# A change to a kernel

A Trainium2 kernel in raw Bass. Each change is traced through the code before it is run; then its result is given, and at the end why.

## The kernel

This version passes the check below. Parts that the changes do not touch are left out, as marked.

~~~python
from contextlib import ExitStack
import numpy as np
import concourse.bass as bass
from concourse import mybir
ALU = mybir.AluOpType
ACT = mybir.ActivationFunctionType
AX = mybir.AxisListType
F32 = mybir.dt.float32
F16 = mybir.dt.float16
I32 = mybir.dt.int32
P = 128
B, N, D = 2, 1024, 256
L = 154
H, DK = 16, 64
# ... lines 15 to 19 left out
KC = D // P
STEPS = N // P
# ... lines 22 to 35 left out
WALL = W1T * D + KC * F
W_STEPS = 6
WSLICE = WALL // W_STEPS
WS = 16.0
OUT = 1.0 / (WS * WS)
XS = 1.0 / DK ** 0.5
FS = 32.0
# ... lines 43 to 49 left out
def shift(i, s, d):
    return i + (s + d) // 2, (s + d) % 2
def peeled(i, n):
    return isinstance(i, int) and i == n
def last_tile(i, s):
    return peeled(i, STEPS - 1) and s == 1
def exists(i):
    return not isinstance(i, int) or 0 <= i < STEPS
def wait(eng, sem, value):
    if not isinstance(value, int) or value > 0:
        eng.wait_ge(sem, value)
# ... lines 61 to 65 left out
def xattn_ffn_kernel(nc, x, ctx_in, proj_q, bias_q, proj_k, bias_k, proj_v, bias_v, w_out,
                     w_gate, w_up, w_down, out):
    with ExitStack() as ctx:
        def sb(name, shape, dt):
            return ctx.enter_context(nc.sbuf_tensor(name, shape, dt))
        def sem(name):
            return ctx.enter_context(nc.semaphore(name))
        xs = sb("xs", [P, B, STEPS, D], F32)
        wq_h = sb("wq_h", [P, KC, H * DK], F16)
        wq_l = sb("wq_l", [P, KC, H * DK], F16)
        kT_h = sb("kT_h", [P, B, PAIRS, L], F16)
        kT_l = sb("kT_l", [P, B, PAIRS, L], F16)
        v_h = sb("v_h", [P, B, H * DK], F16)
        v_l = sb("v_l", [P, B, H * DK], F16)
        vl_h = sb("vl_h", [P, B, QUADS, 4, DK], F16)
        vl_l = sb("vl_l", [P, B, QUADS, 4, DK], F16)
        pT = sb("pT", [P, 2, 2, CHUNKS, 2 * P], F16)
        wot_h = sb("wot_h", [P, PAIRS, D], F16)
        wot_l = sb("wot_l", [P, PAIRS, D], F16)
        wffn = sb("wffn", [P, WALL], F32)
        ident = sb("ident", [P, P], F32)
        ident_y = sb("ident_y", [P, P], F32)
        ones = sb("ones", [1, P], F16)
        biasT = sb("biasT", [P, 2 * PAIRS], F32)
# ... lines 90 to 97 stand in the diff
        below = sb("below", [P, 1], F32)
        unused = sb("unused", [P, 2], F32)
        bias_rows = sb("bias_rows", [2 * PAIRS, P], F32)
        RAW = H * KC * DK
        arena = sb("arena", [P, 6 * RAW], F32)
        A2 = KC * W1 + FC * D + 2 * FP_ + 2 * FP_ + F + 6 * D
        arena2 = sb("arena2", [P, A2], F32)
        a2 = arena2[:, :]
        raw = {"q": arena[:, 0:RAW], "k": arena[:, RAW:2 * RAW], "v": a2[:, 0:RAW], "o": a2[:, RAW:2 * RAW]}
        def halves(part, n):
            return (part.bitcast(F16)[:, j * n:(j + 1) * n] for j in range(2))
        wk_h, wk_l = (v.rearrange("p (c n) -> p c n", c=KC) for v in halves(arena[:, 4 * RAW:5 * RAW], RAW))
        wv_h, wv_l = (v.rearrange("p (c n) -> p c n", c=KC) for v in halves(a2[:, 2 * RAW:3 * RAW], RAW))
        CT0 = 3 * RAW
        cT_h, cT_l = (v.rearrange("p (c n) -> p c n", c=KC) for v in halves(a2[:, CT0:CT0 + KC * B * L], KC * B * L))
        ROWS0 = CT0 + KC * B * L
        ctx_rows = a2[0:L // 2, ROWS0:ROWS0 + 2 * B * D].rearrange("p (j d) -> p j d", j=2 * B)
        assert ROWS0 + 2 * B * D <= A2
# ... lines 116 to 118 left out
        q_h, q_l = (raw["q"].bitcast(F16)[:, j * RAW:(j + 1) * RAW]
                    .rearrange("p (a t) -> p a t", a=PAIRS) for j in range(2))
        prob = arena[:, RAW:RAW + 2 * SC].rearrange("p (s n) -> p s n", s=2)
        REST0 = RAW + 2 * SC
        rests = arena[:, REST0:REST0 + 2 * H * RESTP].rearrange("p (s h n) -> p s h n", s=2, h=H)
        assert REST0 + 2 * H * RESTP <= 4 * RAW
        hidT_h, hidT_l = (v.rearrange("p (a n) -> p a n", a=PAIRS) for v in halves(arena[:, 4 * RAW:5 * RAW], RAW))
        QT0 = 5 * RAW
        assert QT0 + 2 * WSLICE <= 6 * RAW
        xn = arena[:, QT0 + 2 * WSLICE:QT0 + 2 * WSLICE + 2 * D].rearrange("p (s d) -> p s d", s=2)
        assert QT0 + 2 * WSLICE + 2 * D <= 6 * RAW
        wtmp = [arena[:, QT0 + j * WSLICE:QT0 + (j + 1) * WSLICE] for j in range(2)]
        cursor = [0]
        def take(n):
            cursor[0] += n
            assert cursor[0] <= A2
            return a2[:, cursor[0] - n:cursor[0]]
        w1_h, w1_l = (take(KC * W1 // 2).bitcast(F16).rearrange("p (c n) -> p c n", c=KC) for _ in range(2))
        wdT = take(FC * D).bitcast(F16).rearrange("p (c n) -> p c n", c=FC)
        hq = take(2 * FP_).rearrange("p (s n) -> p s n", s=2)
        hT_h, hT_l = (take(FP_).bitcast(F16).rearrange("p (s n) -> p s n", s=2) for _ in range(2))
        silu = take(F)
        mark = [RAW]
        def over(n):
            mark[0] += n
            assert mark[0] <= 6 * RAW
            return arena[:, mark[0] - n:mark[0]]
        x_tmp = tuple(over(2 * D) for _ in range(3))
        assert mark[0] <= RAW + SC
# ... lines 148 to 155 stand in the diff
        blk_x = sb("blk_x", [P, 4, 2 * D // BLOCK], F32)
        ps = ctx.enter_context(nc.psum_tensor("ps", [P, 8, 512], F32))
        T_BANK, O_BANK, Q_BANK = 4, 6, 7
        HT_BANK, D_BANK, XT_BANK = 4, 6, 7
        RING = 6
        ld_ctx, ld_k, ld_v, ld_o = sem("ld_ctx"), sem("ld_k"), sem("ld_v"), sem("ld_o")
        ld_x0, ld_x, ld_q, ld_ffn, ld_bias = sem("ld_x0"), sem("ld_x"), sem("ld_q"), sem("ld_ffn"), sem("ld_bias")
        ident_zero, ident_ready = sem("ident_zero"), sem("ident_ready")
        ones_ready, pad_zero = sem("ones_ready"), sem("pad_zero")
        bias_ready = sem("bias_ready")
        w_scaled, w_high, w_low = sem("w_scaled"), sem("w_high"), sem("w_low")
        job_mm, job_high, job_low = sem("job_mm"), sem("job_high"), sem("job_low")
        stats_done, ln_step = sem("stats_done"), sem("ln_step")
        xn_ready, xt_mm, xt_high, xt_low = sem("xn_ready"), sem("xt_mm"), sem("xt_high"), sem("xt_low")
        q_mm, q_high, q_low = sem("q_mm"), sem("q_high"), sem("q_low")
        scored, max_done = sem("scored"), sem("max_done")
        exp_done, rinv_ready, normed = sem("exp_done"), sem("rinv_ready"), sem("normed")
        pt_mm, pt_high, pt_low = sem("pt_mm"), sem("pt_high"), sem("pt_low")
        o_mm, o_high, o_done = sem("o_mm"), sem("o_high"), sem("o_done")
        bv_scaled, bv_high, bv_low, ld_bv = sem("bv_scaled"), sem("bv_high"), sem("bv_low"), sem("ld_bv")
        wscaled, wlowered, wvalued = sem("wscaled"), sem("wlowered"), sem("wvalued")
        wmagic, wsummed, wgrid, wq_done = sem("wmagic"), sem("wsummed"), sem("wgrid"), sem("wq_done")
# ... lines 178 to 184 stand in the diff
        hq_last = sem("hq_last")
        LAST_STEPS = 6
        ht_mm, ht_high, ht_low = sem("ht_mm"), sem("ht_high"), sem("ht_low")
        down_mm, y_ready = sem("down_mm"), sem("y_ready")
        stored = [sem("stored0"), sem("stored1")]
        J_BIAS = 0
        J_CTX = 1
        J_K = J_CTX + KC
        J_END = J_K + PAIRS
        O_ORDER = [("wo", n) for n in range(PAIRS // 2)]
        O_ORDER += [("v", b, n) for b in range(B) for n in range(3)]
# ... lines 196 to 210 left out
        def ht_banks(i, s):
            n = ht_bank(i, s)
            return ps[:, n:n + 2, :].rearrange("p a n -> p (a n)")[:, 0:FP_]
        def bank_of(n):
            return n % RING
        def bank(n):
            return ps[:, bank_of(n), :]
# ... lines 218 to 221 left out
        def rows_in(i, s, g):
            if i == 0 and (s, g) == (0, 2): return 1
            return i + 2 if (s, g) == (1, 4) and exists(i + 2) else None
# ... lines 225 to 239 left out
            return i // (STEPS // B)
        def rows_of(i, s):
            n = 2 * (i % (STEPS // B)) + s
            return slice(n * P, (n + 1) * P)
        def quad_T(part, i, s, g):
            return pT[:, i % 2, part, 4 * g:4 * g + 4, s * P:(s + 1) * P]
        def of_o(job):
            kind, a, j = job
            o = ps[:, O_BANK, :]
            if kind == "v":
                return o, v_h[:, a, j * 512:(j + 1) * 512], v_l[:, a, j * 512:(j + 1) * 512]
# ... lines 251 to 256 stand in the diff
            sp.dma_start(ctx_rows, ctx_in.rearrange("b (s p) d -> p (b s) d", p=L // 2)).then_inc(ld_ctx, 16)
            for j, bias in enumerate((bias_q, bias_k)):
                sp.dma_start(bias_rows[j * PAIRS:(j + 1) * PAIRS, :],
                             bias.rearrange("o (a u) z k -> (o a) (u z k)", u=2)).then_inc(ld_bias, 16)
            def load_proj(name, w, s):
                sp.dma_start(raw[name].rearrange("p (h n) -> p h n", h=H),
                             w.rearrange("h (p c) k -> p h (c k)", c=KC)).then_inc(s, 16)
            load_proj("k", proj_k, ld_k)
            for v in range(2):
                sp.dma_start(xs[:, v, 0], x[0, rows_of(0, v)]).then_inc(ld_x0, 16)
            sp.dma_start(bv_raw, bias_v.rearrange("o h z k -> o (h z k)")).then_inc(ld_bv, 16)
# ... lines 268 to 282 left out
            def store(i):
                for s in range(B):
                    wait(sp, y_ready, 2 * i + s + 1)
# ... lines 286 to 291 left out
        def _(pe):
# ... lines 293 to 296 left out
            def free(n):
                before = [m for m in range(n) if bank_of(m) == bank_of(n)]
                if before:
                    wait(pe, job_low, before[-1] + 1)
            pe.wait_ge(ident_ready, 1)
            pe.wait_ge(ld_bias, 32)
            pe.transpose(bank(J_BIAS)[:, 0:2 * PAIRS], bias_rows[:, :],
                         ident[0:2 * PAIRS, 0:2 * PAIRS]).then_inc(job_mm, 1)
            pe.wait_ge(ld_ctx, 16)
            rows = ctx_rows.rearrange("p j (d c) -> p j c d", c=KC)
            for c in range(KC):
                for j in range(2 * B):
                    last = pe.transpose(bank(J_CTX + c)[:, j * L // 2:(j + 1) * L // 2], rows[:, j, c],
                                        ident[0:L // 2, 0:L // 2])
# ... lines 311 to 319 left out
            def next_o(job):
                wait(pe, o_done, O_AT[job])
                return ps[:, O_BANK, :]
            def turn_o(n):
# ... lines 324 to 326 left out
                for k in range(2):
                    for r in range(KC):
                        last = pe.transpose(o[:, (2 * k + r) * P:(2 * k + r + 1) * P],
                                            wo[:, r, (2 * n + k) * P:(2 * n + k + 1) * P], ident[:, :])
# ... lines 331 to 367 left out
            def project(i, part):
# ... lines 369 to 372 left out
                for s, p in todo[16 * part // 3:16 * (part + 1) // 3]:
                    last = three(ps[:, O_BANK, s * D:(s + 1) * D], hidT_h[:, p, s * P:(s + 1) * P],
                                 hidT_l[:, p, s * P:(s + 1) * P], wot_h[:, p], wot_l[:, p], p == 0, p == PAIRS - 1)
                if part == 2: last.then_inc(o_mm, 1)
            def turn_x(i):
                pe.wait_ge(xn_ready, i + 1)
                wait(pe, q_low, QUADS * i)
                v = xn.rearrange("p s (d c) -> p s c d", c=KC)
                for c in range(KC):
                    for s in range(B):
                        last = pe.transpose(ps[:, Q_BANK, (2 * c + s) * P:(2 * c + s + 1) * P], v[:, s, c], ident[:, :])
                last.then_inc(xt_mm, 1)
            def query(i, j):
# ... lines 386 to 389 left out
                else:
                    wait(pe, q_low, j - 1)
                for k in range(2):
                    p = 2 * j + k
                    for c in range(KC):
                        last = three(ps[:, q_bank(i, j), k * 256:(k + 1) * 256], wq_h[:, c, p * P:(p + 1) * P],
                                     wq_l[:, c, p * P:(p + 1) * P], xnT_h[:, c], xnT_l[:, c], c == 0, c == KC - 1)
                last.then_inc(q_mm, 1)
            def score(i, s, j):
# ... lines 399 to 401 left out
                wait(pe, exp_done, n - 1)
                for k in range(2):
                    p = 2 * j + k
                    for n, (q, kt) in enumerate(((q_h, kT_h), (q_h, kT_l), (q_l, kT_h))):
                        for u in range(2):
                            r = slice(u * DK, (u + 1) * DK)
                            last = pe.matmul(ps[:, 2 * (j % 2) + u, k * L:(k + 1) * L], q[r, p, s * P:(s + 1) * P],
                                             kt[r, batch(i), p], start=n == 0, stop=n == 2)
                last.then_inc(scored, 1)
            def turn_p(i, s, g):
                pe.wait_ge(normed, QUADS * (2 * i + s) + last_quad(g) + 1)
                wait(pe, pt_low, GROUPS * (2 * i + s) + g - 1)
                for k in range(4):
                    h = 4 * g + k
                    v = prob[:, s, h * L:h * L + P] if g < QUADS else rests[:, s, 4 * k:4 * k + 4].rearrange("p h n -> p (h n)")
                    last = pe.transpose(ps[:, T_BANK + (s + g) % 2, k * P:(k + 1) * P], v, ident[:, :])
                last.then_inc(pt_mm, 1)
            def turn_weights(jobs):
                for n in jobs:
# ... lines 421 to 426 left out
                    o = ps[:, wt_bank(n), :]
                    if kind == "w1":
                        for k in range(min(4, W1T - j0)):
                            last = pe.transpose(o[:, k * P:(k + 1) * P], w_tiles[:, j0 + k, c * P:(c + 1) * P], ident[:, :])
                    else:
                        for k in range(2):
                            m = min(P, F - (j0 + k) * P)
                            for r in range(KC):
                                last = pe.transpose(o[0:m, k * D + r * P:k * D + (r + 1) * P],
                                                    wd_tiles[:, r, (j0 + k) * P:(j0 + k) * P + m], ident[:, :])
                    last.then_inc(wt_mm, 1)
            def attention(i):
                n = i + 1
                for s in range(B):
                    ni, ns = shift(i, s, 1)
                    for g in range(GROUPS):
                        if g < QUADS and exists(ni): score(ni, ns, g)
# ... lines 444 to 446 left out
                        if not exists(ni): turn_weights(jobs_of(g))
                        if i == 0: first_o(s, g)
                        if i > 0 and (s, g) in HEADS: heads(i - 1, HEADS.index((s, g)))
                        if (s, g) in queries(i) and exists(n): query(n, queries(i).index((s, g)))
# ... lines 451 to 457 left out
                        pe.wait_ge(bv_low, 1)
                        pe.wait_ge(ones_ready, 1)
                    b, j = divmod(n - PAIRS // 2, 3)
                    values(b, j) if j < 2 else rest_values(b)
            turn_x(0)
            pe.wait_ge(w_low, 2)
            for j in range(QUADS):
                query(0, j)
            pe.wait_ge(job_low, J_END)
            for j in range(QUADS):
                score(0, 0, j)
# ... lines 469 to 482 stand in the diff
                        last = three(ps[:, m, 0:GU], xnT_h[:, c, s * P:(s + 1) * P], xnT_l[:, c, s * P:(s + 1) * P],
                                     w1_h[:, c, m * GU:(m + 1) * GU], w1_l[:, c, m * GU:(m + 1) * GU],
                                     c == 0, c == KC - 1)
                last.then_inc(gu_mm, 1)
            def turn_h(i, s):
                t = 2 * i + s
                if last_tile(i, s):
                    pe.wait_ge(hq_last, LAST_STEPS)
                else:
                    pe.wait_ge(hq_done, t + 1)
                if ht_bank(i, s) == HT_BANK:
                    wait(pe, ht_low, t - 2 if last_tile(i, s) else t)
                else:
                    pe.wait_ge(hid_ready, 2 * STEPS)
                for c in range(FC):
                    last = pe.transpose(ps[:, ht_bank(i, s) + c // 4, (c % 4) * P:(c % 4 + 1) * P],
                                        hq[:, s, c * P:(c + 1) * P], ident[:, :])
                last.then_inc(ht_mm, 1)
            def down(i, s):
# ... lines 502 to 504 left out
                wait(pe, y_ready, t)
                pe.matmul(ps[:, D_BANK, 0:D], ident_y[:, :], xs[:, s, i], start=True, stop=False)
                for c in range(FC):
                    last = three(ps[:, D_BANK, 0:D], hT_h[:, s, c * P:(c + 1) * P], hT_l[:, s, c * P:(c + 1) * P],
                                 wdT[:, c, 0:D], wdT[:, c, D:2 * D], False, c == FC - 1)
                last.then_inc(down_mm, 1)
            def ffn(i):
                for s in range(B):
                    turned, summed = shift(i, s, -TURN_LAG), shift(i, s, -DOWN_LAG)
# ... lines 514 to 519 left out
                    if not (peeled(i, 0) and s == 0) and exists(shift(i, s, 1)[0]): turn_xq(*shift(i, s, 1))
                    if peeled(i, 0): turn_weights(down_jobs(s))
                    if peeled(i, 2) and s == 0: pe.wait_ge(wt_low, len(WT_JOBS))
                    if exists(summed[0]): down(*summed)
                    if exists(turned[0]): turn_h(*turned)
# ... lines 525 to 539 left out
        def _(act):
            def split_part(name, high, scale, c):
                act.activation(heads_of(high, c), by_chunk(name)[:, c], ACT.Copy, scale=scale).then_inc(w_high, 1)
            def split_proj(name, high, scale):
                for c in range(KC):
                    split_part(name, high, scale, c)
            for c in range(KC):
                act.wait_ge(job_mm, J_CTX + c + 1)
                act.activation(cT_h[:, c], bank(J_CTX + c)[:, 0:B * L], ACT.Copy).then_inc(job_high, 1)
# ... lines 549 to 551 left out
            act.activation(bv_raw, bv_raw, ACT.Copy, scale=WS).then_inc(bv_scaled, 1)
            act.wait_ge(bv_scaled, 1)
            act.activation(bv_h, bv_raw, ACT.Copy).then_inc(bv_high, 1)
# ... lines 555 to 564 left out
            def x_high(i):
                act.wait_ge(xt_mm, i + 1)
                act.activation(xnT_h[:, :, :].rearrange("p c t -> p (c t)"), ps[:, Q_BANK, :], ACT.Copy,
                               scale=XS).then_inc(xt_high, 1)
            x_high(0)
            def o_high_part(job):
                act.wait_ge(o_mm, O_AT[job] + 1)
                if job[0] == "wo":
                    n = job[1]
                    act.activation(wot_h[:, 2 * n:2 * n + 2].rearrange("p a d -> p (a d)"), ps[:, O_BANK, :], ACT.Copy,
                                   scale=WS).then_inc(o_high, 1)
                elif job[0] == "v" and job[2] == 2:
                    for r in range(4):
                        at = slice(RESTP * r, RESTP * r + REST)
                        last = act.activation(vl_h[at, job[1], :, r], ps[at, O_BANK, 0:QUADS * DK].rearrange("p (a k) -> p a k", k=DK),
                                              ACT.Copy)
                    last.then_inc(o_high, 1)
                else:
                    o, high, _ = of_o(job)
                    act.activation(high, o, ACT.Copy).then_inc(o_high, 1)
            def q_high_part(i, j):
                act.wait_ge(q_mm, QUADS * i + j + 1)
                for k in range(2):
                    last = act.activation(q_h[:, 2 * j + k], ps[:, q_bank(i, j), k * 256:(k + 1) * 256], ACT.Identity,
                                          bias=biasT[:, 2 * j + k:2 * j + k + 1])
                last.then_inc(q_high, 1)
            def exps(i, s, j):
                act.wait_ge(max_done, QUADS * (2 * i + s) + j + 1)
                for k in range(4):
                    h = 4 * j + k
                    last = act.activation(prob[:, s, h * L:(h + 1) * L],
                                          ps[:, 2 * (j % 2) + k % 2, (k // 2) * L:(k // 2 + 1) * L],
# ... lines 597 to 599 left out
            def p_high(i, s, g):
                t = 2 * i + s
                act.wait_ge(pt_mm, GROUPS * t + g + 1)
                act.activation(quad_T(0, i, s, g), ps[:, T_BANK + (s + g) % 2, :].rearrange("p (c n) -> p c n", c=4),
                               ACT.Copy).then_inc(pt_high, 1)
            def weights_high(jobs):
                for n in jobs:
                    kind, c, j0 = WT_JOBS[n]
                    act.wait_ge(wt_mm, n + 1)
                    o = ps[:, wt_bank(n), :]
                    if kind == "w1":
                        w = min(4, W1T - j0) * P
                        last = act.activation(w1_h[:, c, j0 * P:j0 * P + w], o[:, 0:w], ACT.Copy, scale=-FS)
                    else:
                        for k in range(2):
                            m = min(P, F - (j0 + k) * P)
                            last = act.activation(wdT[0:m, j0 + k, 0:D], o[0:m, k * D:(k + 1) * D], ACT.Copy, scale=-FS)
                    last.then_inc(wt_high, 1)
            def magnitude_h(i, s):
                v, _, m = h_tmp[s]
                act.wait_ge(hvalued, 2 * i + s + 1)
                act.activation(m, v, ACT.Abs, scale=GRID).then_inc(hmagic, 1)
            def magnitude_x(i):
                v, _, m = x_tmp
                act.wait_ge(xvalued, i + 1)
                act.activation(m, v, ACT.Abs, scale=GRID).then_inc(xmagic, 1)
            def normalised(dst, i, done):
                for s in range(B):
                    last = act.activation(dst[:, s], xs[:, s, bass.ds(i, 1), :].rearrange("p o d -> p (o d)"), ACT.Identity,
                                          bias=ln[:, SHIFT, bass.ds(s * STEPS + i, 1)],
                                          scale=ln[:, RSTD, bass.ds(s * STEPS + i, 1)])
                last.then_inc(done, 1)
            def normal_x(i):
                wait(act, xvalued, i)
# ... lines 634 to 641 stand in the diff
                    ni, ns = shift(i, s, 1)
                    for g in range(GROUPS):
                        if g > 0 and exists(ni): exps(ni, ns, g - 1)
                        p_high(i, s, g)
                        if not exists(ni):
                            if g == 1: magnitude_x(0)
                            weights_high(jobs_of(g))
                        if i == 0 and s == 0 and g == 1:
                            act.wait_ge(ln_step, 2 * LN_STEPS)
                            normalised(xn, 1, xn_ready)
                        if rows_in(i, s, g): x_high(rows_in(i, s, g))
                        if i == 0: o_high_part(O_ORDER[GROUPS * s + g])
                        if i > 0 and (s, g) in HEADS: o_high_part(("pv", i - 1, HEADS.index((s, g))))
                        if (s, g) in queries(i) and exists(n): q_high_part(n, queries(i).index((s, g)))
                        if s == 1 and g == 2 and exists(n + 1): normalised(xn, n + 1, xn_ready)
                        if s == 1 and g == 3 and 0 < i <= W_STEPS:
                            act.wait_ge(wvalued, i)
                            act.activation(wtmp[1], wtmp[0], ACT.Abs, scale=GRID).then_inc(wmagic, 1)
                        if peeled(i, STEPS - 1) and s == 0 and g == GROUPS - 1:
# ... lines 661 to 673 left out
            def silu_gate(i, s):
                act.wait_ge(gu_mm, 2 * i + s + 1)
                act.activation(silu.rearrange("p (m n) -> p m n", m=2), ps[:, 0:2, 0:GU], ACT.Silu,
                               scale=1.0 / FS).then_inc(silu_done, 1)
            def h_high(i, s):
                act.wait_ge(ht_mm, 2 * i + s + 1)
                act.activation(hT_h[:, s], ht_banks(i, s),
                               ACT.Copy, scale=-HS).then_inc(ht_high, 1)
            def y_copy(i, s):
                act.wait_ge(down_mm, 2 * i + s + 1)
                wait(act, stored[s], 16 * i)
                act.activation(y[:, s], ps[:, D_BANK, 0:D], ACT.Copy, scale=1.0 / (HS * FS)).then_inc(y_ready, 1)
            def ffn(i):
                for s in range(B):
                    turned, summed = shift(i, s, -TURN_LAG), shift(i, s, -DOWN_LAG)
                    silu_gate(i, s)
                    if (i, s) in LAST_HEADS: o_high_part(("pv", STEPS - 1, LAST_HEADS.index((i, s))))
                    if s == 0 and exists(i + 2): normal_x(i + 2)
# ... lines 692 to 701 stand in the diff
            xq_high(0, 1)
            act.activation(unused[:, 1:2], biasT[:, 0:1], ACT.Silu)
            act.wait_ge(pad2_zero, 1)
            magnitude_x(1)
            steps(act, ffn, first=3, last=STEPS - 2)
            last = 2 * STEPS - 1
            h_high(*step_of(last - 2))
            y_copy(*step_of(last - 3))
            act.wait_ge(down_mm, last - 2)
            h_high(*step_of(last - 1))
            y_copy(*step_of(last - 2))
# ... lines 713 to 717 left out
        def _(dve):
            dve.wait_ge(job_mm, J_BIAS + 1)
            for n, scale in enumerate((XS, 1.0)):
                last = dve.tensor_scalar(biasT[:, n * PAIRS:(n + 1) * PAIRS], bank(J_BIAS)[:, n * PAIRS:(n + 1) * PAIRS],
                                         scale, None, ALU.mult)
            last.then_inc(bias_ready, 1)
            dve.wait_ge(bias_ready, 1)
            dve.tensor_scalar(ln[:, 7, 0:1], biasT[:, 0:1], 1.0, None, ALU.mult).then_inc(job_low, 1)
            for c in range(KC):
                dve.wait_ge(job_high, c + 1)
                dve.tensor_tensor(cT_l[:, c], bank(J_CTX + c)[:, 0:B * L], cT_h[:, c], ALU.subtract).then_inc(job_low, 1)
            dve.wait_ge(ld_k, 16)
            for c in range(KC):
                dve.wait_ge(w_high, c + 1)
                last = dve.scalar_tensor_tensor(heads_of(wk_l, c), by_chunk("k")[:, c], 1.0, heads_of(wk_h, c),
                                                ALU.mult, ALU.subtract)
# ... lines 734 to 737 left out
            def layernorm(t0, t1, base, parts=range(2 + NEWTON)):
# ... lines 739 to 746 left out
                if 0 in parts:
                    done(dve.tensor_tensor(r[0], st[:, 1], st[:, 4], ALU.add), False)
                    done(dve.tensor_tensor(r[1], st[:, 1], st[:, 4], ALU.subtract), False)
                    done(dve.tensor_tensor(r[2], st[:, 2], st[:, 5], ALU.add))
                    done(dve.tensor_scalar(r[MEAN], r[0], 0.5, None, ALU.mult), False)
                    done(dve.scalar_tensor_tensor(r[3], r[1], 0.25, r[1], ALU.mult, ALU.mult), False)
                    done(dve.tensor_scalar(r[4], r[2], 1.0 / D, EPS, ALU.mult, ALU.add))
                    done(dve.tensor_tensor(r[5], r[4], r[3], ALU.add))
                if 1 in parts:
                    done(dve.tensor_scalar(r[6].bitcast(I32), r[5].bitcast(I32), 1, None, ALU.logical_shift_right))
                    done(dve.tensor_scalar(r[RSTD].bitcast(I32), r[6].bitcast(I32), -1.0, float(0x5F375A00), ALU.mult, ALU.add))
                for k in range(NEWTON):
                    if 2 + k in parts:
                        done(dve.scalar_tensor_tensor(r[6], r[RSTD], -0.5, r[RSTD], ALU.mult, ALU.mult))
                        done(dve.tensor_tensor(r[7], r[6], r[5], ALU.mult))
                        done(dve.scalar_tensor_tensor(r[RSTD], r[7], 1.5, r[RSTD], ALU.add, ALU.mult))
                if 1 + NEWTON in parts:
                    done(dve.scalar_tensor_tensor(r[SHIFT], r[MEAN], -1.0, r[RSTD], ALU.mult, ALU.mult))
                assert step[0] <= base + LN_STEPS
            def o_low_part(job):
                dve.wait_ge(o_high, O_HIGH_AT[job] + 1)
                if job[0] == "wo":
                    n = job[1]
                    dve.scalar_tensor_tensor(wot_l[:, 2 * n:2 * n + 2].rearrange("p a d -> p (a d)"), ps[:, O_BANK, :], WS,
                                             wot_h[:, 2 * n:2 * n + 2].rearrange("p a d -> p (a d)"),
                                             ALU.mult, ALU.subtract).then_inc(o_done, 1)
                elif job[0] == "v" and job[2] == 2:
                    for r in range(4):
                        at = slice(RESTP * r, RESTP * r + REST)
                        last = dve.tensor_tensor(vl_l[at, job[1], :, r], ps[at, O_BANK, 0:QUADS * DK].rearrange("p (a k) -> p a k", k=DK),
                                                 vl_h[at, job[1], :, r], ALU.subtract)
                    last.then_inc(o_done, 1)
                else:
                    o, high, low = of_o(job)
                    dve.tensor_tensor(low, o, high, ALU.subtract).then_inc(o_done, 1)
            def normalise_x(i):
                for s in range(B):
                    last = dve.tensor_scalar(xn[:, s], xs[:, s, bass.ds(i, 1), :].rearrange("p o d -> p (o d)"),
                                             ln[:, MEAN, bass.ds(s * STEPS + i, 1)], ln[:, RSTD, bass.ds(s * STEPS + i, 1)],
                                             ALU.subtract, ALU.mult)
# ... lines 787 to 793 left out
            def scale_proj(name, ld):
                dve.wait_ge(ld, 16)
                dve.tensor_scalar(raw[name], raw[name], WS, None, ALU.mult).then_inc(w_scaled, 1)
            for p in range(PAIRS):
                dve.wait_ge(job_high, J_K + p)
                dve.scalar_tensor_tensor(kT_l[:, :, p], bank(J_K + p)[:, 0:B * L].rearrange("p (b n) -> p b n", b=B),
                                         biasT[:, PAIRS + p:PAIRS + p + 1], kT_h[:, :, p], ALU.add,
                                         ALU.subtract).then_inc(job_low, 1)
            def q_low_part(i, j):
                dve.wait_ge(q_high, QUADS * i + j + 1)
                for k in range(2):
                    last = dve.scalar_tensor_tensor(q_l[:, 2 * j + k], ps[:, q_bank(i, j), k * 256:(k + 1) * 256],
                                                    biasT[:, 2 * j + k:2 * j + k + 1], q_h[:, 2 * j + k],
                                                    ALU.add, ALU.subtract)
                last.then_inc(q_low, 1)
            def row_max(i, s, j):
                n = QUADS * (2 * i + s) + j + 1
                dve.wait_ge(scored, n)
                v = ps[:, 2 * (j % 2):2 * (j % 2) + 2, 0:PW].rearrange("p u (k n) -> p u k n", k=2)
# ... lines 813 to 817 left out
            def p_low(i, s, g):
                dve.wait_ge(pt_high, GROUPS * (2 * i + s) + g + 1)
                dve.tensor_tensor(quad_T(1, i, s, g), ps[:, T_BANK + (s + g) % 2, :].rearrange("p (c n) -> p c n", c=4),
                                  quad_T(0, i, s, g), ALU.subtract).then_inc(pt_low, 1)
            def add_attention(i):
# ... lines 823 to 825 left out
                dve.scalar_tensor_tensor(xv, ps[:, O_BANK, :].rearrange("p (s d) -> p s d", s=2), OUT, xv,
                                         ALU.mult, ALU.add).then_inc(o_done, 1)
# ... lines 828 to 830 left out
            def block_scales(src, r, done, t):
                amax, scale, inv = r
                dve.tensor_reduce(amax, blocks(src), AX.X, ALU.max, apply_absolute_value=True).then_inc(done, 1)
                dve.wait_ge(done, 3 * t + 1)
                dve.tensor_scalar(scale, amax, SIXTH, 1e-12, ALU.mult, ALU.max).then_inc(done, 1)
                dve.wait_ge(done, 3 * t + 2)
                dve.reciprocal(inv, scale).then_inc(done, 1)
            def weights_low(jobs):
                for n in jobs:
                    kind, c, j0 = WT_JOBS[n]
                    dve.wait_ge(wt_high, n + 1)
                    o = ps[:, wt_bank(n), :]
                    if kind == "w1":
                        w = min(4, W1T - j0) * P
                        last = dve.scalar_tensor_tensor(w1_l[:, c, j0 * P:j0 * P + w], o[:, 0:w], -FS,
                                                        w1_h[:, c, j0 * P:j0 * P + w], ALU.mult, ALU.subtract)
                    else:
                        for k in range(2):
                            m = min(P, F - (j0 + k) * P)
                            last = dve.scalar_tensor_tensor(wdT[0:m, j0 + k, D:2 * D], o[0:m, k * D:(k + 1) * D], -FS,
                                                            wdT[0:m, j0 + k, 0:D], ALU.mult, ALU.subtract)
                    last.then_inc(wt_low, 1)
            def scales_x(i):
                wait(dve, xq_done, i)
                dve.wait_ge(xnormed, i + 1)
                block_scales(both(xnorm), [blk_x[:, r] for r in range(3)], xscaled, i)
            def minus_grid(tmp, summed, done, t):
                v, _, m = tmp
                dve.scalar_tensor_tensor(v, m, 1.5 * GRID, v, ALU.max, ALU.add).then_inc(summed, 1)
                dve.wait_ge(summed, t + 1)
                dve.scalar_tensor_tensor(v, m, 1.5 * GRID, v, ALU.max, ALU.subtract).then_inc(done, 1)
# ... lines 862 to 871 stand in the diff
                    ni, ns = shift(i, s, 1)
                    for g in range(GROUPS):
                        if g < QUADS and exists(ni): row_max(ni, ns, g)
                        if g > 0 and exists(ni): inverse(ni, ns, g - 1)
                        p_low(i, s, g)
                        if rows_in(i, s, g): x_low(rows_in(i, s, g))
                        if s == 0 and g == 0 and i >= 2: add_attention(i - 2)
                        w = i - 1 if 0 < i <= W_STEPS else None
                        if w is not None and s == 1 and g == 4:
                            dve.wait_ge(wmagic, w + 1)
                            minus_grid((wtmp[0], None, wtmp[1]), wsummed, wgrid, w)
                        if i == 0: o_low_part(O_ORDER[GROUPS * s + g])
                        if i > 0 and (s, g) in HEADS: o_low_part(("pv", i - 1, HEADS.index((s, g))))
                        if (s, g) in queries(i) and exists(n): q_low_part(n, queries(i).index((s, g)))
                        if w is not None and s == 0 and g == 2:
                            wait(dve, wq_done, w)
                            block_scales(wffn[:, bass.ds(w * WSLICE, WSLICE)], [blk_w[:, r] for r in range(3)], wscaled, w)
                        if peeled(i, W_STEPS + 1) and s == 0:
                            if g == 0: dve.wait_ge(stats_done, 2 * STEPS + 2 * W_STEPS)
                            layernorm(0, W_STEPS, 2 * LN_STEPS, [g])
                        if peeled(i, STEPS - 1) and s == 0 and g == GROUPS - 1: scales_x(0)
                        if not exists(ni):
                            if g == 1: grid_x(0)
                            weights_low(jobs_of(g))
            def x_low(i):
                dve.wait_ge(xt_high, i + 1)
                dve.scalar_tensor_tensor(xnT_l[:, :, :].rearrange("p c t -> p (c t)"), ps[:, Q_BANK, :], XS,
                                         xnT_h[:, :, :].rearrange("p c t -> p (c t)"), ALU.mult, ALU.subtract).then_inc(xt_low, 1)
# ... lines 900 to 919 left out
            stats_of(7)
            inverse(0, 0, 1)
            row_max(0, 0, 3)
            dve.wait_ge(stats_done, 2 * STEPS)
            layernorm(1, STEPS, LN_STEPS, [0])
            inverse(0, 0, 2)
            layernorm(1, STEPS, LN_STEPS, [1])
            layernorm(1, STEPS, LN_STEPS, [2])
            inverse(0, 0, 3)
            for k in range(3, 2 + NEWTON):
                layernorm(1, STEPS, LN_STEPS, [k])
# ... lines 931 to 939 stand in the diff
                dve.wait_ge(silu_done, t + 1)
                dve.scalar_tensor_tensor(hid[:, s].rearrange("p (m n) -> p m n", m=2), ps[:, 2:4, 0:GU], 1.0 / FS,
                                         silu.rearrange("p (m n) -> p m n", m=2), ALU.mult, ALU.mult).then_inc(hid_ready, 1)
            def scales_h(i, s):
                t = 2 * i + s
                wait(dve, hq_done, t - 1)
                dve.wait_ge(hid_ready, t + 1)
                block_scales(hid[:, s], [blk_h[:, s, r] for r in range(3)], hscaled, t)
            def grid_h(i, s):
                dve.wait_ge(hmagic, 2 * i + s + 1)
                minus_grid(h_tmp[s], hsummed, hgrid, 2 * i + s)
            def quantise_last(i, s):
# ... lines 952 to 958 left out
                then(dve.tensor_tensor(blocks(v), blocks(hid[:, s]), spread(blk_h[:, s, 2]), ALU.mult), 1)
                then(dve.tensor_scalar(e.bitcast(I32), v.bitcast(I32), 0x7F800000, None, ALU.bitwise_and), 2)
                then(dve.tensor_scalar(m, e, 1.0, MAGIC, ALU.max, ALU.mult), 3)
                then(dve.scalar_tensor_tensor(e, v, BELOW, m, ALU.mult, ALU.add), 4)
                dve.wait_ge(ht_mm, t - 1)
                then(dve.tensor_tensor(e, m, e, ALU.subtract), 5)
                then(dve.tensor_tensor(blocks(hq[:, s, 0:F]), blocks(e), spread(blk_h[:, s, 1]), ALU.mult), LAST_STEPS)
            def h_low(i, s):
                dve.wait_ge(ht_high, 2 * i + s + 1)
                dve.scalar_tensor_tensor(hT_l[:, s], ht_banks(i, s), -HS, hT_h[:, s], ALU.mult, ALU.subtract).then_inc(ht_low, 1)
            def ffn(i):
                for s in range(B):
                    if s == 0 and exists(i + 1): grid_x(i + 1)
                    if s == 1 and exists(i + 2): scales_x(i + 2)
# ... lines 973 to 979 stand in the diff
                        dve.wait_ge(stats_done, 4 * STEPS)
                        layernorm(W_STEPS, STEPS, 3 * LN_STEPS)
                    if last_tile(i, s): h_low(*shift(i, s, -TURN_LAG))
                    if exists(shift(i, s, -1)[0]): grid_h(*shift(i, s, -1))
                    if last_tile(i, s):
                        h_low(*shift(i, s, -2))
                    elif exists(shift(i, s, -TURN_LAG)[0]):
                        h_low(*shift(i, s, -TURN_LAG))
                    if last_tile(i, s): quantise_last(i, s)
            steps(dve, ffn, first=2, last=STEPS - 2)
            for t in range(2 * STEPS - 2, 2 * STEPS):
                h_low(*step_of(t))
        @block.gpsimd
        def _(pool):
            pool.memset(below[:, :], BELOW)
            pool.memset(ident[:, :], 0.0).then_inc(ident_zero, 1)
            pool.wait_ge(ident_zero, 1)
            pool.affine_select(out=ident[:, :], in_=ident[:, :], compare_op=ALU.not_equal, fill=1.0, base=0,
# ... lines 998 to 1007 left out
            pool.tensor_tensor(bv_l, bv_raw, bv_h, ALU.subtract).then_inc(bv_low, 1)
            for n, name, high, low in ((1, "q", wq_h, wq_l), (2, "v", wv_h, wv_l)):
                for c in range(KC):
                    pool.wait_ge(w_high, KC * n + c + 1)
                    last = pool.tensor_tensor(heads_of(low, c), by_chunk(name)[:, c], heads_of(high, c), ALU.subtract)
                last.then_inc(w_low, 1)
            def norm(i, s, j):
                pool.wait_ge(rinv_ready, QUADS * (2 * i + s) + j + 1)
                v = prob[:, s, j * QW:(j + 1) * QW].rearrange("p (h n) -> p h n", h=4)
                r = rinv[:, s, 4 * j:4 * j + 4].unsqueeze(2)
                pool.tensor_tensor(rests[:, s, 4 * j:4 * j + 4, 0:REST], v[:, :, P:L], r.to_broadcast([P, 4, REST]), ALU.mult)
                pool.tensor_tensor(v[:, :, 0:P], v[:, :, 0:P], r.to_broadcast([P, 4, P]), ALU.mult).then_inc(normed, 1)
            def value(v, src, r, scaled, lowered, valued, t):
                pool.wait_ge(scaled, 3 * t + 3)
                pool.tensor_tensor(r[3], r[2], below[:, :].to_broadcast([P, r[2].shape[1]]), ALU.mult).then_inc(lowered, 1)
                pool.wait_ge(lowered, t + 1)
                pool.tensor_tensor(blocks(v), blocks(src), spread(r[3]), ALU.mult).then_inc(valued, 1)
# ... lines 1025 to 1031 stand in the diff
                norm(0, 0, j)
            def attention(i):
                if i == 2:
                    pool.wait_ge(o_done, O_AT[("pv", 0, 0)])
                    pool.memset(wdT[:, FC - 1, :].bitcast(F32), 0.0)
                    pool.memset(hq[:, :, F:FP_], 0.0).then_inc(pad2_zero, 1)
                for s in range(B):
                    ni, ns = shift(i, s, 1)
                    for j in range(QUADS):
                        if exists(ni): norm(ni, ns, j)
                        if s == 0 and j == 3 and 0 < i <= W_STEPS:
                            value(wtmp[0], wffn[:, bass.ds((i - 1) * WSLICE, WSLICE)], [blk_w[:, r] for r in range(4)],
                                  wscaled, wlowered, wvalued, i - 1)
                    if s == 1 and 0 < i <= W_STEPS:
                        pool.wait_ge(wgrid, i)
                        pool.tensor_tensor(blocks(wffn[:, bass.ds((i - 1) * WSLICE, WSLICE)]), blocks(wtmp[0]), spread(blk_w[:, 1]),
                                           ALU.mult).then_inc(wq_done, 1)
            steps(pool, attention, last=W_STEPS)
# ... lines 1050 to 1055 stand in the diff
            def round_h(i, s):
                t = 2 * i + s
                wait(pool, ht_mm, t - 1)
                pool.wait_ge(hgrid, t + 1)
                pool.tensor_tensor(blocks(hq[:, s, 0:F]), blocks(h_tmp[s][0]), spread(blk_h[:, s, 1]), ALU.mult).then_inc(hq_done, 1)
            def ffn(i):
                for s in range(B):
                    if s == 0 and exists(i + 1): round_x(i + 1)
# ... lines 1064 to 1069 stand in the diff
def kernel(**inputs):
    import numpy as _np
    import concourse.bacc as _bacc
    from concourse import mybir as _mybir
    from concourse.bass_utils import run_bass_kernel_spmd as _run
    nc = _bacc.Bacc("TRN2", target_bir_lowering=False, num_devices=1)
    arrays, args = {}, []
    for name in _INS:
        a = _np.ascontiguousarray(inputs[name])
        arrays[f"in_{name}_dram"] = a
        args.append(nc.dram_tensor(f"in_{name}_dram", a.shape, _mybir.dt.from_np(a.dtype), kind="ExternalInput").ap())
    args.append(nc.dram_tensor("out_dram", (B, N, D), _mybir.dt.float32, kind="ExternalOutput").ap())
# ... lines 1082 to 1084 left out
~~~

## The check

Each version is built for the chip and then run in the instruction-level simulator with its race detector on. The run must end, and the outputs must be finite and agree with the reference within bounds. A version can fail by a data race, a semaphore race, a deadlock, NaN or inf, wrong values, a read of memory that it has not written, or a refusal by the build. The simulator fills memory that was never written with NaN and refuses most reads of bytes that still belong to an earlier tile. The race detector takes semaphore waits and drains, with what follows from them, as order. Queue order serves between TensorE's matmuls and transposes, except in the row-tile case below; on another engine it does not order a compute instruction's write after an earlier compute instruction's read, whatever the distance. It also counts as data races, when nothing orders them, two engines on one PSUM bank and 32-partition quadrant, reads included; two matmuls from different row tiles of one tiling mode into one bank and quadrant; and two Pool instructions in which different Q7 cores both read or both write the same 16 partitions, the cores being counted from each operand's start partition. A wait on an engine's compute instruction covers its earlier compute instructions. Most reads of SBUF or PSUM bytes last written under another tensor's name are refused, padding included.

## Change 1, to the kernel above

~~~diff
--- before.py
+++ after.py
@@ -90,8 +90,8 @@
         stats = sb("stats", [P, B * STEPS, 6], F32)
         ln = sb("ln", [P, 11, B * STEPS], F32)
         MEAN, RSTD, SHIFT = 8, 9, 10
-        xnT_h = sb("xnT_h", [P, KC, B * P], F16)
-        xnT_l = sb("xnT_l", [P, KC, B * P], F16)
+        xnT = sb("xnT", [P, 2, KC, B * P], F16)
+        xnT_h, xnT_l = xnT[:, 0], xnT[:, 1]
         negmax = sb("negmax", [P, 2, H], F32)
         rsum = sb("rsum", [P, 2, H], F32)
         rinv = sb("rinv", [P, 2, H], F32)
@@ -148,8 +148,11 @@
         hid = over(2 * F).rearrange("p (s n) -> p s n", s=2)
         h_tmp = [tuple(over(F) for _ in range(3)), (over(F), wtmp[0], wtmp[1])]
         assert mark[0] <= 4 * RAW
+        ident16 = over(P // 2).bitcast(F16)
+        assert mark[0] <= 4 * RAW
         y = take(2 * D).rearrange("p (s n) -> p s n", s=2)
         xq = take(2 * D).rearrange("p (s n) -> p s n", s=2)
+        xq16 = xn.rearrange("p s n -> p (s n)").bitcast(F16).rearrange("p (a s n) -> p a s n", a=2, s=2)
         xnorm = take(2 * D).rearrange("p (s n) -> p s n", s=2)
         blk_w = sb("blk_w", [P, 4, F // BLOCK], F32)
         blk_h = sb("blk_h", [P, 2, 4, F // BLOCK], F32)
@@ -178,7 +181,8 @@
         wt_mm, wt_high, wt_low, pad2_zero = sem("wt_mm"), sem("wt_high"), sem("wt_low"), sem("pad2_zero")
         xnormed, xscaled, xvalued, xlowered = sem("xnormed"), sem("xscaled"), sem("xvalued"), sem("xlowered")
         xmagic, xsummed, xgrid, xq_done = sem("xmagic"), sem("xsummed"), sem("xgrid"), sem("xq_done")
-        xqt_mm, xqt_high, xqt_low = sem("xqt_mm"), sem("xqt_high"), sem("xqt_low")
+        xqt_mm, xqt_out = sem("xqt_mm"), sem("xqt_out")
+        xq_high_done, xq_split, ident16_ready = sem("xq_high_done"), sem("xq_split"), sem("ident16_ready")
         gu_mm, silu_done, hid_ready = sem("gu_mm"), sem("silu_done"), sem("hid_ready")
         hscaled, hlowered, hvalued = sem("hscaled"), sem("hlowered"), sem("hvalued")
         hmagic, hsummed, hgrid, hq_done = sem("hmagic"), sem("hsummed"), sem("hgrid"), sem("hq_done")
@@ -251,6 +255,7 @@
             return o, both(hidT_h[:, 2 * j:2 * j + 2]), both(hidT_l[:, 2 * j:2 * j + 2])
         w_tiles = wffn[:, 0:W1T * D].rearrange("p (j d) -> p j d", j=W1T)
         wd_tiles = wffn[:, W1T * D:WALL].rearrange("p (r f) -> p r f", r=KC)
+        xq_bank = ps[:, XT_BANK, :].bitcast(F16)
         block = ctx.enter_context(nc.Block())
         @block.sync
         def _(sp):
@@ -469,14 +474,17 @@
             steps(pe, attention)
             def turn_xq(i, s):
                 t = 2 * i + s
-                pe.wait_ge(xq_done, i + 1)
-                wait(pe, xqt_low, t)
-                for c in range(KC):
-                    last = pe.transpose(ps[:, XT_BANK, c * P:(c + 1) * P], xq[:, s, c * P:(c + 1) * P], ident[:, :])
+                pe.wait_ge(xq_split, i + 1)
+                wait(pe, xqt_out, t)
+                if t == 0: pe.wait_ge(ident16_ready, 1)
+                for a in range(2):
+                    for c in range(KC):
+                        last = pe.transpose(xq_bank[:, (a * KC + c) * P:(a * KC + c + 1) * P],
+                                            xq16[:, a, s, c * P:(c + 1) * P], ident16[:, :])
                 last.then_inc(xqt_mm, 1)
             def gate_up(i, s):
                 t = 2 * i + s
-                pe.wait_ge(xqt_low, t + 1)
+                pe.wait_ge(xqt_out, t + 1)
                 wait(pe, hid_ready, t)
                 for m in range(4):
                     for c in range(KC):
@@ -634,8 +642,13 @@
                 normalised(xnorm, i, xnormed)
             def xq_high(i, s):
                 act.wait_ge(xqt_mm, 2 * i + s + 1)
-                act.activation(xnT_h[:, :, s * P:(s + 1) * P], ps[:, XT_BANK, 0:D].rearrange("p (c t) -> p c t", c=KC),
-                               ACT.Copy, scale=-1.0).then_inc(xqt_high, 1)
+                act.activation(xnT[:, :, :, s * P:(s + 1) * P].rearrange("p a c t -> p (a c) t"),
+                               xq_bank[:, 0:2 * D].rearrange("p (a t) -> p a t", a=2 * KC),
+                               ACT.Copy, scale=-1.0).then_inc(xqt_out, 1)
+            def xq_cast(i):
+                wait(act, xqt_mm, 2 * i)
+                act.wait_ge(xq_done, i + 1)
+                act.activation(xq16[:, 0], xq, ACT.Copy).then_inc(xq_high_done, 1)
             def attention(i):
                 n = i + 1
                 for s in range(B):
@@ -692,10 +705,13 @@
                     if not (peeled(i, 0) and s == 0) and exists(shift(i, s, 1)[0]): xq_high(*shift(i, s, 1))
                     if peeled(i, 0): weights_high(down_jobs(s))
                     if exists(shift(i, s, -1)[0]): magnitude_h(*shift(i, s, -1))
+                    if s == 0 and exists(i + 1): xq_cast(i + 1)
                     if exists(turned[0]): h_high(*turned)
                     if exists(summed[0]): y_copy(*summed)
                     if peeled(i, 2) and s == 1: act.wait_ge(ln_step, 4 * LN_STEPS)
                     if s == 1 and exists(i + 2): magnitude_x(i + 2)
+            act.activation(ident16, ident[:, :], ACT.Copy).then_inc(ident16_ready, 1)
+            xq_cast(0)
             xq_high(0, 0)
             o_high_part(("pv", STEPS - 1, 0))
             normal_x(1)
@@ -862,10 +878,6 @@
             def grid_x(i):
                 dve.wait_ge(xmagic, i + 1)
                 minus_grid(x_tmp, xsummed, xgrid, i)
-            def xq_low(i, s):
-                dve.wait_ge(xqt_high, 2 * i + s + 1)
-                dve.scalar_tensor_tensor(xnT_l[:, :, s * P:(s + 1) * P], ps[:, XT_BANK, 0:D].rearrange("p (c t) -> p c t", c=KC),
-                                         -1.0, xnT_h[:, :, s * P:(s + 1) * P], ALU.mult, ALU.subtract).then_inc(xqt_low, 1)
             def attention(i):
                 n = i + 1
                 for s in range(B):
@@ -931,9 +943,7 @@
             dve.wait_ge(ld_ffn, 80)
             steps(dve, attention, last=W_STEPS)
             add_attention(STEPS - 2)
-            xq_low(0, 0)
             o_low_part(("pv", STEPS - 1, 0))
-            xq_low(0, 1)
             scales_x(1)
             def hidden(i, s):
                 t = 2 * i + s
@@ -973,7 +983,6 @@
                     hidden(i, s)
                     if (i, s) in LAST_HEADS: o_low_part(("pv", STEPS - 1, LAST_HEADS.index((i, s))))
                     if (i, s) == (1, 1): add_attention(STEPS - 1)
-                    if not (peeled(i, 0) and s == 0) and exists(shift(i, s, 1)[0]): xq_low(*shift(i, s, 1))
                     scales_h(i, s)
                     if peeled(i, 0): weights_low(down_jobs(s))
                     if (i, s) == (2, 0):
@@ -1025,7 +1034,6 @@
             def value_x(i):
                 value(x_tmp[0], both(xnorm), [blk_x[:, r] for r in range(4)], xscaled, xlowered, xvalued, i)
             def round_x(i):
-                wait(pool, xqt_mm, 2 * i)
                 pool.wait_ge(xgrid, i + 1)
                 pool.tensor_tensor(blocks(both(xq)), blocks(x_tmp[0]), spread(blk_x[:, 1]), ALU.mult).then_inc(xq_done, 1)
             for j in range(QUADS):
@@ -1050,6 +1058,10 @@
             value_x(0)
             round_x(0)
             value_x(1)
+            def split_x(i):
+                pool.wait_ge(xq_high_done, i + 1)
+                pool.tensor_tensor(xq16[:, 1], xq, xq16[:, 0], ALU.subtract).then_inc(xq_split, 1)
+            split_x(0)
             def value_h(i, s):
                 t = 2 * i + s
                 value(h_tmp[s][0], hid[:, s], [blk_h[:, s, r] for r in range(4)], hscaled, hlowered, hvalued, t)
@@ -1064,6 +1076,7 @@
                     if s == 1 and exists(i + 2): value_x(i + 2)
                     if not last_tile(i, s): value_h(i, s)
                     if exists(shift(i, s, -1)[0]): round_h(*shift(i, s, -1))
+                    if s == 0 and exists(i + 1): split_x(i + 1)
             steps(pool, ffn, first=2, last=STEPS - 2)
 _INS = ['x', 'ctx_1024', 'L0_xattn_proj_q', 'L0_xattn_bias_q', 'L0_xattn_proj_k', 'L0_xattn_bias_k',
         'L0_xattn_proj_v', 'L0_xattn_bias_v', 'L0_xattn_w_out', 'L0_ffn_w_gate', 'L0_ffn_w_up', 'L0_ffn_w_down']
~~~

### Trace

1. The diff, hunk by hunk.
- H1: `xnT_h`, `xnT_l` become halves of one tensor `xnT` [P, 2, KC, B*P] F16.
- H2: `ident16` is `over(P // 2)` in `arena`; `xq16` is an F16 view of `xn` in `arena`, [P, 2, 2, 256].
- H3: `xqt_high`, `xqt_low` go; `xqt_out`, `xq_high_done`, `xq_split`, `ident16_ready` come.
- H4: `xq_bank` is bank 7 viewed as F16.
- H5: `turn_xq` does four F16 transposes from `xq16`; waits move to `xq_split`, `xqt_out`, `ident16_ready`; `gate_up` waits `xqt_out`.
- H6: `xq_high` copies both halves into `xnT`; new `xq_cast` on ACT.
- H7: `xq_cast(i + 1)` in ACT `ffn`; the `ident16` copy and `xq_cast(0)` after attention.
- H8, H9, H10: DVE `xq_low` and its calls removed.
- H11: `wait(pool, xqt_mm, 2 * i)` removed from `round_x`.
- H12, H13: Pool `split_x`, called for 0 and for `i + 1`.

2. Numbers. KC = 2, STEPS = 8, RAW = 16*2*64 = 2048. The same bytes are allocated for `xnT` as for the two old tensors. `xn` is 512 fp32, so 1024 F16 = 2*2*256, and the view fits. `xq16[:, 0]` covers `xn[:, 0]`, `xq16[:, 1]` covers `xn[:, 1]`.

3. Does `ident16` fit? The passing assert `QT0 + 2 * WSLICE + 2 * D <= 6 * RAW` gives WSLICE <= 768. `magnitude_h` writes `wtmp[1]` of `h_tmp[1]` from its `over(F)` of width F, so WSLICE = F <= 768. `mark` = 2048 + 1536 + 2F + 4F <= 8192, so F = 768 would leave no room for 64 more. But `m = min(P, F - ...)` and `hq[:, :, F:FP_]` show F is not a multiple of 128, and `ht_banks` keeps FP_ within two banks; with BLOCK-multiples such as F = 704, mark = 7808 and 7872 fits. The value of F is left out.

4. Does the `ident16` write overlap live attention data? SC appears to be H*L = 2464, so REST0 = 6976. The four heads `rests[:, s, 4 * k:4 * k + 4]` that `turn_p` transposes fill 128 columns, so RESTP = 32 and `rests` spans 6976 to 8000. For F = 704 `ident16` is 7808 to 7872, inside `rests[:, 1]` (7488 to 8000), heads 10 and 11. Last reader: `turn_p(7, 1, 4)` on PE, then `pt_mm`. ACT runs `p_high(7, 1, 4)` with `act.wait_ge(pt_mm, GROUPS * t + g + 1)` before leaving attention, and that transpose had waited on `normed`. The write is ordered behind both Pool's write and PE's read. Reads of `ident16` start at `turn_xq(0, 0)` behind `ident16_ready`, and ACT's read of `ident` is ordered through PE's `ident_ready` wait and `job_mm`.

5. Legality of the transposes. Input, identity and output are all F16. The Trainium skill, PSUM — Partial Sum Buffer, states that transposes write the input dtype uncast, and that 2-byte elements land correctly when runs are unit-step, even and word-aligned. Offsets 0, 128, 256, 384 with length 128 meet this. ACT only reads the F16 view. Bank 7 now has one reader in this phase: PE waits `xqt_out >= t` before overwriting, ACT waits `xqt_mm >= t + 1`.

6. `xn` reuse. The last `turn_x(7)` reads `xn`; ACT's `x_high(7)` waits `xt_mm >= 8` at i = 5, (s, g) = (1, 4). ACT's own `normalised(xn, 7)` is covered through `xn_ready` then `xt_mm`. `xq_cast(0)` comes later, and `split_x(0)` follows it by `xq_high_done`. All accesses go under the name `arena`.

7. `xq16` overwrite per step. `xq_cast(k)` waits `xqt_mm >= 2k`, so `turn_xq(k-1, 1)` has finished reading both halves. That transpose waited `xq_split >= k`, so `split_x(k-1)`, which reads `xq16[:, 0]`, is complete too. `split_x(k)` inherits this through `xq_high_done >= k + 1`.

8. The removed wait in `round_x`. `round_x(k)` overwrites `xq`. Its readers are now `xq_cast(k-1)` on ACT and `split_x(k-1)` on Pool. Is the write ordered after them? `split_x(k-1)` waits `xq_high_done >= k` on Pool's queue earlier, which covers the ACT read. The Pool read is on the same engine, and the check does not take queue order for a write after a read, so a semaphore chain is needed. The only wait in `round_x(k)` is `xgrid >= k + 1`. `grid_x(k)` waits `xmagic >= k + 1`, raised by ACT's `magnitude_x(k)`.

9. Middle trip, k = 3. ACT issues `magnitude_x(3)` at the end of (i, s) = (1, 1). Earlier in that same slot `xq_high(*shift(1, 1, 1))` = `xq_high(2, 0)` waits `xqt_mm >= 5`. That is `turn_xq(2, 0)`, which waited `xq_split >= 3`, the completion of `split_x(2)`. The chain closes. k = 2: slot (0, 1), `xq_high(1, 0)` waits `xqt_mm >= 3`, which follows `xq_split >= 2`. k = 7: slot (5, 1), `xq_high(6, 0)` waits 13, following `xq_split >= 7`.

10. First trip, k = 1. `magnitude_x(1)` stands in the ACT prologue after `xq_high(0, 0)` and `xq_high(0, 1)`, which wait `xqt_mm >= 1` and 2; `turn_xq(0, 0)` waited `xq_split >= 1`. `split_x(0)` is therefore complete before `round_x(1)`.

11. Deadlock in the prologue? Pool runs `round_x(0)`, `value_x(1)`, `split_x(0)`. `value_x(1)` waits `xscaled >= 6`, from DVE's `scales_x(1)`. `scales_x(1)` waits `xnormed >= 2`, from ACT's `normal_x(1)`. The ACT order is `xq_cast(0)`, `xq_high(0, 0)`, `o_high_part(...)`, `normal_x(1)`. `xq_high(0, 0)` waits `xqt_mm >= 1`, from `turn_xq(0, 0)`, which waits `xq_split >= 1`, from `split_x(0)`, which Pool issues after `value_x(1)`.

12. Is `xnormed` 2 reachable earlier? `normalised(xnorm, i, xnormed)` increments once per `normal_x`. The calls are `normal_x(1)` here, `normal_x(i + 2)` in `ffn`, and the one for 0, which `scales_x(0)` needs at (7, 0) and which stands in lines left out. `scales_x(i)` waiting `i + 1` shows one count per index, so the value is 1 until `normal_x(1)`. `value(...)` waits `3 * t + 3` = 6, and only `block_scales` in `scales_x` raises `xscaled`, three per call; it stays 3. The cycle: Pool waits on DVE, DVE on ACT, ACT on PE, PE on Pool. Before the change `turn_xq(0, 0)` waited `xq_done >= 1` from `round_x(0)`, which precedes `value_x(1)`, so no cycle existed. Steps 8 to 10 hold only for code that is never reached.

13. Anything earlier? `xq_cast(0)` waits `xq_done >= 1` and completes. DVE's `o_low_part(("pv", 7, 0))` waits on `o_high` from an ACT instruction behind `xq_high(0, 0)`, so DVE stops even sooner. Dropping `xq_low` removes its waits on `xqt_high`; no access reached before the stall depends on them. In attention the `xnT` halves keep their bytes and waits.

14. Weighing. The build could refuse only if step 3's assert fails, which depends on an unseen F and looks unlikely. No race was found before the FFN prologue. The wait cycle of steps 11 and 12 holds on every schedule, so the forecast is a deadlock at `turn_xq(0, 0)`.

Verdict before the run: it deadlocks (chance of passing: 3 in 100).

### Result

The version deadlocked.

~~~text
DeadlockException: Deadlock detected!
simulate(): machine quiescent with 25 timeline(s) still parked — deadlock:
  core 0 I-3187: parked on SemWait { wait: SyncWait { sync_type: semaphore, id: 166, ant_name: Some("xq_split"), wait_mode: sem_ge_imm, wait_value: Some(1), wait_reg: None }, receive_overhead_ns: 12 }
  core 0 I-5087: parked on SemWait { wait: SyncWait { sync_type: semaphore, id: 163, ant_name: Some("xqt_mm"), wait_mode: sem_ge_imm, wait_value: Some(1), wait_reg: None }, receive_overhead_ns: 8 }
  core 0 I-6223: parked on SemWait { wait: SyncWait { sync_type: semaphore, id: 138, ant_name: Some("o_high"), wait_mode: sem_ge_imm, wait_value: Some(39), wait_reg: None }, receive_overhead_ns: 7 }
  core 0 I-6870: parked on SemWait { wait: SyncWait { sync_type: semaphore, id: 156, ant_name: Some("xscaled"), wait_mode: sem_ge_imm, wait_value: Some(6), wait_reg: None }, receive_overhead_ns: 35 }
[cut]
~~~

## Trying a fix

Steps 11 and 12 found it: `xq_split` 1 (PE), `xqt_mm` 1 (ACT), `o_high` 39 (DVE), stopped before `scales_x(1)`, and `xscaled` 6 (Pool) are that cycle; the message is cut after them. The repair must issue `split_x(0)` before `value_x(1)`.

~~~diff
--- before.py
+++ after.py
@@ -1058,9 +1058,9 @@
             value_x(0)
             round_x(0)
-            value_x(1)
             def split_x(i):
                 pool.wait_ge(xq_high_done, i + 1)
                 pool.tensor_tensor(xq16[:, 1], xq, xq16[:, 0], ALU.subtract).then_inc(xq_split, 1)
             split_x(0)
+            value_x(1)
             def value_h(i, s):
                 t = 2 * i + s
~~~

`split_x(0)` now needs only `xq_cast(0)`, which needs `round_x(0)`, so PE, ACT and DVE reach `scales_x(1)`. In later trips `split_x(i + 1)` follows only work whose waits earlier slots meet, and steps 9 and 10 still order `round_x`. The remaining risk is an order that the removed DVE waits once gave, such as `w1_l` before `gate_up`; the `o_done` wait of the last heads likely supplies it. A pass is likely. Chance of passing: 83 in 100.

The patched version passed the check.

The run confirms that the wait cycle is gone and that the check finds no second fault; the patched version was not run on a chip. The patch cures the fault and keeps the whole change. It gives up only the chance for `value_x(1)` to be issued ahead of `split_x(0)`. The forecast's order of `w1_l` before `gate_up` rests on left-out lines, and no run tested it alone. Two of its sentences went too far. The repair need not move `split_x(0)`: ACT's `normal_x(1)` ahead of `xq_high(0, 0)`, together with DVE's `scales_x(1)` ahead of `o_low_part(("pv", STEPS - 1, 0))`, would break the same cycle (not run). In later trips `split_x(i + 1)` also stands behind `value_h(i, 0)`, whose wait is met by `scales_h(i, 0)` of the same slot, not of an earlier one. That closes no cycle, because the FFN work of tile (i, 0) needs `split_x(i)` and not `split_x(i + 1)`.

## Why change 1 failed

The rule comes from the code: a wait cannot be met by an increment issued behind a wait that depends on it. Before the change, `turn_xq` waited on `xq_done`, raised by `round_x(0)` ahead of `value_x(1)`.

A chip would hang too (not run): the Trainium skill, Debugging Trainium Hangs, lists unsatisfiable semaphore waits as a cause of hangs.

The trace in hindsight. Steps 11 and 12 decided it, and the deadlock bears them out. Step 13 placed VectorE's real stop on `o_high`, ahead of the `xnormed` wait that step 11 used. Steps 3 and 4 rested on guessed F = 704, SC and RESTP, and step 12 on the left-out `normal_x(0)` call. The run got past the build, which settles step 3's assert. The patched version keeps `round_x` without the `xqt_mm` wait, so the checker accepted the ordering examined in steps 8 to 10.

To carry over. When a change moves a consumer's wait to a semaphore raised by a new instruction on another engine, follow each wait that stands ahead of that instruction in its engine's program, first trip included, and check that none leads back to the consumer.
